# A change to a kernel

A Trainium2 kernel in raw Bass. Each change is traced through the code before it is run; then its result is given, and at the end why.

## The inputs

From the reference program:

~~~python
kernel_name = 'mk_adj_preln_d2_adj_64_abb032'
_drawn_inputs = setup_inputs
def setup_inputs(seed: int = 0):
    np.random.seed(seed)
    _w = jnp.asarray
    def _rec_inputs():
        import jax
        import jax.numpy as jnp
        _gk = jax.random.key(seed)
        x = -0.006082 + 1.001 * jax.random.normal(jax.random.fold_in(_gk, 1), (8192, 64), jnp.float32)
        _a = jax.random.bernoulli(jax.random.fold_in(_gk, 2), 0.000976562, (8192, 8192))
        _a = jnp.logical_or(_a, jnp.swapaxes(_a, -1, -2))
        _a = jnp.logical_or(_a, jnp.eye(8192, dtype=bool))
        adj = _a.astype(jnp.int32)
        return x, adj
    x, adj = _rec_inputs()
    def _L0_gnn_setup():
        import jax, jax.numpy as jnp
        import numpy as np
        ALPHA = 0.2
        NEG_INF = -9000000000000000.0
        key = jax.random.key(seed)
        k1, k2, k3, k4 = jax.random.split(key, 4)
        N, F_IN, F_OUT = (1024, 64, 64)
        h = jax.random.normal(k1, (N, F_IN), dtype=jnp.float32)
        adj = jax.random.randint(k2, (N, N), 0, 2, dtype=jnp.int32)
        lim_W = 1.414 * np.sqrt(6.0 / (F_IN + F_OUT))
        W = jax.random.uniform(k3, (F_IN, F_OUT), minval=-lim_W, maxval=lim_W, dtype=jnp.float32)
        lim_a = 1.414 * np.sqrt(6.0 / (2 * F_OUT + 1))
        a = jax.random.uniform(k4, (2 * F_OUT, 1), minval=-lim_a, maxval=lim_a, dtype=jnp.float32)
        return {'h': h, 'adj': adj, 'W': W, 'a': a}
    _L0_gnn_all = _L0_gnn_setup()
    _L0_gnn_in = {k: v for k, v in _L0_gnn_all.items() if k in ('W', 'a', )}
    del _L0_gnn_all
    def _L1_gnn_setup():
        import jax, jax.numpy as jnp
        import numpy as np
        N = 8192
        F_IN = 64
        F_OUT = 64
        ALPHA = 0.2
        NEG_INF = -9000000000000000.0
        key = jax.random.key(seed)
        k1, k2, k3, k4 = jax.random.split(key, 4)
        h = jax.random.normal(k1, (N, F_IN), dtype=jnp.float32)
        adj = jax.random.randint(k2, (N, N), 0, 2, dtype=jnp.int32)
        W = jax.random.normal(k3, (F_OUT, F_IN), dtype=jnp.float32) * (1.0 / np.sqrt(F_IN))
        a = jax.random.normal(k4, (2 * F_OUT,), dtype=jnp.float32) * (1.0 / np.sqrt(2 * F_OUT))
        return {'h': h, 'adj': adj, 'W': W, 'a': a}
    _L1_gnn_all = _L1_gnn_setup()
    _L1_gnn_in = {k: v for k, v in _L1_gnn_all.items() if k in ('W', 'a', )}
    del _L1_gnn_all
    return {
        "x": x,
        "adj": adj,
        "L0_gnn_W": _L0_gnn_in["W"],
        "L0_gnn_a": _L0_gnn_in["a"],
        "L1_gnn_W": _L1_gnn_in["W"],
        "L1_gnn_a": _L1_gnn_in["a"],
    }
def setup_inputs(seed=0):
    import zlib
    import numpy as np
    out = dict(_drawn_inputs(seed))
    spreads = {}
    factors = {}
    for name, (base, spread) in spreads.items():
        noise = np.random.default_rng([zlib.crc32(name.encode()), seed]).standard_normal(out[name].shape)
        drawn = base * np.exp(spread * noise) if base else spread * noise
        out[name] = jnp.asarray(drawn.astype(out[name].dtype))
    for name, factor in factors.items():
        out[name] = (out[name] * factor).astype(out[name].dtype)
    return out
~~~

## The kernel

This version passes the check below. Parts that the changes do not touch are left out, as marked.

~~~python
from contextlib import ExitStack
import numpy as np
import concourse.bass as bass
from concourse import mybir
ALU = mybir.AluOpType
ACT = mybir.ActivationFunctionType
AX = mybir.AxisListType
F32 = mybir.dt.float32
BF16 = mybir.dt.bfloat16
FP16 = mybir.dt.float16
FP8 = mybir.dt.float8e4
I32 = mybir.dt.int32
U16 = mybir.dt.uint16
U8 = mybir.dt.uint8
P = 128
LEAK = 0.2
EPS = 1e-5
BITS = 16
MARK = 0x40
MARKS = 0x4040
STEEP = 1e20
SPREAD = 12.0
TALL = 16.0
SEED = 2.0 ** -80
FAR = 1e30
def gat2_kernel(nc, x, adj, w0, a0, w1, a1, out):
    N, F = x.shape
    TILES = N // P
    GT = 4
    GROUP = GT * P
    GROUPS = N // GROUP
    GTS = (4, 8)
    LGROUPS = tuple(TILES // gt for gt in GTS)
    CTS = (8, 4)
    CHUNKS = tuple(TILES // ct for ct in CTS)
    UTS = (32, 16)
    UNPACKED = 2
    CPU = 4
    BLOCK = CTS[0] * GTS[0] * P
    LAYER = (0, LGROUPS[0] * CHUNKS[0])
    WPT = P // BITS
    LW = 1024
    LT = LW // P
    STEPS = N // LW
    GSTEPS = GT * STEPS
    PACE = GSTEPS // CHUNKS[0]
    AHEAD = 6 * PACE
    NAT = 8
    STAGES = 8
    OWN_BANKS = 2
    H = F + 1
    PARTS = 2
    PIECE = PARTS * H
    COLS = (0, PIECE, 2 * PIECE, 3 * PIECE)
    TOP = 2.0 ** 14
    QT = TILES // 4
    QB = QT // GT
    SB = 8
    SPLITS = TILES // SB
    TOG = 4
    EARLY = 3
    SPANS = (((0, 4),), ((0, EARLY), (EARLY, 4)))
    TURN = (0, 4)
    PROJ = (2, 6)
    ALL = 2 * GSTEPS
    FINISH = 6
# ... lines 67 to 69 left out
    def steps_at(c, limit):
        return [s for s in range(AHEAD + c * PACE, AHEAD + (c + 1) * PACE) if s < limit]
    def words_at(c, limit):
        done = [s + 1 for s in range(AHEAD + (c - 2) * PACE, AHEAD + (c - 1) * PACE) if (s + 1) % STEPS == 0]
        return [d // STEPS - 1 for d in done if d <= limit]
    def own_tiles(L, g, c):
        if L == 1:
            return int(c % 4 != 3 and not (isinstance(g, int) and g == 0 and c < 4))
        return int(c % 2 == 1 or (isinstance(g, int) and g >= GROUPS - 2))
# ... lines 79 to 91 left out
    def chunk(L, g, c):
        return g * CHUNKS[L] + (LAYER[L] + c)
    def where(L, r, e, side):
        if L == 0:
            return r, e
        q = 2 * r + e
        early = q < 3 * OWN_BANKS
        return q // 3 + (6 if early and side else 0), q % 3
    def last_in_bank(L, r, side):
        bank = where(L, r, 1, side)[0]
        return max(k for k in range(GTS[L]) if bank in (where(L, k, 0, side)[0], where(L, k, 1, side)[0]))
    with ExitStack() as ctx:
        def sb(name, shape, dt):
            return ctx.enter_context(nc.sbuf_tensor(name, shape, dt))
        def sem(name):
            return ctx.enter_context(nc.semaphore(name))
        x1 = nc.dram_tensor("x1_scratch", (N, F), F32)
        s_dram = nc.dram_tensor("s_scratch", (2, N), F32)
        d_dram = nc.dram_tensor("d_scratch", (2, N), F32)
        y_general = nc.dram_tensor("y_general", (2, N, F), F32)
        psum = ctx.enter_context(nc.psum_tensor("psum", [P, 8, 512], F32))
# ... lines 113 to 149 left out
        uv = sb("uv", [P, 2, TILES], F32)
# ... lines 151 to 163 left out
        def later(width):
            at[0] += width
            assert at[0] <= (STAGES + NAT) * LW // 2
            return stage_f[:, at[0] - width:at[0]]
# ... lines 168 to 172 left out
        sums_of = (sums0, sums1)
        total_of = (total0, total1)
        x_tiles = (x_tile0, x_tile1)
        y_tiles = (y_tile0, y_tile1)
        hneg_of = (hneg0, hneg1)
        th_of = (th0, th1)
        ex_of = (ex0, ex1)
        tmp_of = (tmp0, tmp1)
        rden_of = (rden0, rden1)
# ... lines 182 to 199 left out
        LC = 8
        vlow = toggle[:, :].bitcast(F32).rearrange("p (c j) -> p c j", j=LW)
        vhigh = work_f[:, TILES * F:2 * TILES * F].rearrange("p (c j) -> p c j", j=LW)
        scores = [vlow[:, c, :] if c < LC // 2 else vhigh[:, c - LC // 2, :] for c in range(LC)]
        nat = natural.rearrange("p s w -> p (s w)").bitcast(U8)
        adj_chunk = nat[:, 0:4 * LW].bitcast(I32)
        masked_d = nat[:, 0:4 * LW].bitcast(F32)
        d_row = nat[:, 4 * LW:8 * LW].bitcast(F32)
        leaked = d_row
# ... lines 209 to 211 left out
        chunk_max = small[:, 2 * P:2 * P + LC]
        chunk_sum = small[:, 2 * P + LC:2 * P + 2 * LC]
        col = [small[:, 3 * P + k:3 * P + k + 1] for k in range(6)]
        s_cur, row_max, row_leak, minus_max, row_sum, row_inv = col
# ... lines 216 to 256 left out
        chunk_used = sem("chunk_used")
        unpacked = sem("unpacked")
        anded = sem("anded")
        masks_ready = sem("masks_ready")
        bank_done = sem("bank_done")
        bank_free = sem("bank_free")
        sums_free = sem("sums_free")
        neg_ready = sem("neg_ready")
        tanh_ready = sem("tanh_ready")
        finish_step = sem("finish_step")
        y_ready = sem("y_ready")
        xt_in = sem("xt_in")
        y_stored = sem("y_stored")
        def pair(name):
            return [sem(f"{name}_{l}") for l in range(2)]
        unsafe_ready = sem("unsafe_ready")
        gen_d_turn = pair("gen_d_turn")
        gen_d_copied = pair("gen_d_copied")
        gen_d_stored = pair("gen_d_stored")
        gen_x_in = pair("gen_x_in")
        gen_in = pair("gen_in")
        gen_masked = pair("gen_masked")
        gen_scores = pair("gen_scores")
        gen_probs = pair("gen_probs")
        gen_turned = pair("gen_turned")
        gen_lhs = pair("gen_lhs")
        gen_mm = pair("gen_mm")
        gen_neg = pair("gen_neg")
        gen_tanh = pair("gen_tanh")
        gen_y = pair("gen_y")
        gen_y_stored = pair("gen_y_stored")
        gen_fixed = pair("gen_fixed")
        gen_step = pair("gen_step")
        def when_unsafe(eng, L, body):
            eng.wait_ge(unsafe_ready, L + 1)
            flag_value = eng.value_load(unsafe[0:1, L:L + 1], min_val=0, max_val=2)
            with eng.If(flag_value > 0):
                body()
        def settled(eng):
            eng.sem_inc(apart, 1)
        adj_t = adj.rearrange("(r p) (l w) -> r p l w", p=P, w=LW)
        block = ctx.enter_context(nc.Block())
        src_of = [x, x1[:, :]]
        dst_of = [x1[:, :], out]
        @block.sync
        def _(sp):
# ... lines 303 to 307 left out
            def load_x(L, q0, q1):
                src = src_of[L].rearrange("(t p) f -> p t f", p=P)
                for q in range(q0, q1):
                    sp.dma_start(xall[L][:, q * QT:(q + 1) * QT, :], src[:, q * QT:(q + 1) * QT, :]).then_inc(x_in[q], 16)
            def store_s(L):
                sp.wait_ge(s_copied, L + 1)
                sp.dma_start(s_dram[L].rearrange("(t p) -> t p", p=P), s_turned).then_inc(s_stored, 16)
                sp.wait_ge(s_stored, 16 * (L + 1))
            def move(L, g):
                gg = g + L * LGROUPS[0]
                gt = GTS[L]
                src = src_of[L].rearrange("(t p) f -> p t f", p=P)
                dst = dst_of[L].rearrange("(t p) f -> p t f", p=P)
                if not (isinstance(g, int) and gg == 0):
                    sp.wait_ge(finish_step, gg * FINISH)
                settled(sp)
                sp.dma_start(x_tiles[L][:, :, :], src[:, bass.ds(g * gt, gt), :]).then_inc(xt_in, 16)
                sp.wait_ge(y_ready, gg + 1)
                settled(sp)
                sp.dma_start(dst[:, bass.ds(g * gt, gt), :], y_tiles[L][:, :, :]).then_inc(y_stored, 16)
                sp.wait_ge(y_stored, (gg + 1) * 16)
                settled(sp)
            def load_row(L, g):
                gg = g + L * LGROUPS[0]
                rows = GTS[L] * P
                if not (isinstance(g, int) and g + L == 0):
                    sp.wait_ge(row_in, gg * 16)
                into = s_rows[L]
                sp.dma_start(into[:, g % 2, :] if isinstance(g, int) else into[:, bass.ds(g % 2, 1), :].rearrange("p o i -> p (o i)"),
                             s_dram[L:L + 1, bass.ds(g * rows, rows)].to_broadcast((P, rows))).then_inc(row_in, 16)
            def general(L):
                sp.wait_ge(gen_d_copied[L], 1)
                sp.dma_start(d_dram[L].rearrange("(t p) -> t p", p=P), d_turned).then_inc(gen_d_stored[L], 16)
                sp.wait_ge(gen_d_stored[L], 16)
                with sp.Fori(0, TILES) as r:
                    sp.dma_start(x_gen, src_of[L].rearrange("(t p) f -> t p f", p=P)[bass.ds(r, 1)]
                                 .rearrange("t p f -> (t p) f")).then_inc(gen_x_in[L], 16)
                    for c in range(LC):
                        sp.wait_ge(gen_masked[L], r * LC + (c + 1))
                        settled(sp)
                        sp.dma_start(adj_chunk, adj_t[bass.ds(r, 1), :, c, :].rearrange("r p w -> (r p) w")
                                     ).then_inc(gen_in[L], 16)
                        sp.dma_start(d_row, d_dram[L:L + 1, c * LW:(c + 1) * LW].to_broadcast((P, LW))
                                     ).then_inc(gen_in[L], 16)
                    sp.wait_ge(gen_y[L], r + 1)
                    settled(sp)
                    sp.dma_start(y_general[L].rearrange("(t p) f -> t p f", p=P)[bass.ds(r, 1)]
                                 .rearrange("t p f -> (t p) f"), y_gen).then_inc(gen_y_stored[L], 16)
                    sp.wait_ge(gen_y_stored[L], (r + 1) * 16)
                    settled(sp)
            def replace(L, q0, q1, nth):
                rows = slice(q0 * QT * P, q1 * QT * P)
                sp.dma_start(dst_of[L][rows, :], y_general[L][rows, :]).then_inc(gen_fixed[L], 16)
                sp.wait_ge(gen_fixed[L], 16 * nth)
            load_x(0, 0, 4)
# ... lines 363 to 368 left out
            with sp.Fori(2, GROUPS) as g:
                sp.wait_ge(masks_ready, (g - 1) * CHUNKS[0])
                settled(sp)
                load_row(0, g)
# ... lines 373 to 378 left out
            when_unsafe(sp, 0, lambda: replace(0, EARLY, 4, 2))
            load_x(1, EARLY, 4)
            store_s(1)
            when_unsafe(sp, 1, lambda: general(1))
            load_row(1, 0)
            load_row(1, 1)
            with sp.Fori(2, LGROUPS[1]) as g:
                sp.wait_ge(masks_ready, (g - 1) * CHUNKS[1] + LAYER[1])
                settled(sp)
                load_row(1, g)
                move(1, g - 2)
            move(1, LGROUPS[1] - 2)
            move(1, LGROUPS[1] - 1)
            when_unsafe(sp, 1, lambda: replace(1, 0, 4, 1))
        @block.scalar
        def _(act):
            act.sem_inc(stored, 2)
            act.sem_inc(bank_free, GT)
            def store_words(g, k):
                r = g * GT + k
                act.wait_ge(packed, (r + 1) * STEPS + NAT)
                settled(act)
                nc.scalar.copy(words[:, :, bass.ds(r * WPT, WPT)],
                               psum[:, 4 + k % 2, 0:TILES * WPT].rearrange("p (t w) -> p t w", t=TILES)
                               ).then_inc(stored, 1)
            def square_of(L, q):
                act.wait_ge(centred, 4 * L + q + 1)
                if L == 1 and q >= 2:
                    act.wait_ge(var_sums, 4 * L + q - 1)
                nc.scalar.activation(square[L][q], xall[L][:, q * QT:(q + 1) * QT, :], ACT.Square
                                     ).then_inc(squared, 1)
            def root(L, span):
                q0, q1 = SPANS[L][span]
                t = slice(q0 * QT, q1 * QT)
                act.wait_ge(var_ready, L + span + 1)
                nc.scalar.activation(std[:, t], var[:, t], ACT.Sqrt).then_inc(std_ready, 1)
            def rectify(L, b0, b1):
                for b in range(b0, b1):
                    act.wait_ge(turned, L * GROUPS + b + 1)
                    nc.scalar.activation(ht[:, b % 2, :], psum[:, TURN[L] + b % 2, 0:2 * P], ACT.Relu
                                         ).then_inc(ht_ready, 1)
                    if L == 0 and b % 8 == 7:
                        store_words(0, b // 8)
            def prepare(L):
                act.wait_ge(s_turn, L + 1)
                nc.scalar.copy(s_turned, psum[0:TILES, TURN[L], 0:P]).then_inc(s_copied, 1)
                act.wait_ge(exp_in, L + 1)
                nc.scalar.activation(dg[:, 0, :], sd[:, :, 1], ACT.Exp, bias=shift[:, 0:1])
                nc.scalar.activation(dg[:, 1, :], sd[:, :, 1], ACT.Exp, bias=shift[:, 1:2], scale=LEAK)
                nc.scalar.activation(uv[:, 0, :], zc[:, 2, :], ACT.Exp)
                nc.scalar.activation(uv[:, 1, :], zc[:, 3, :], ACT.Exp).then_inc(exp_ready, 1)
                when_unsafe(act, L, lambda: general(L))
                def round_off(i):
                    for k in range(2):
                        for e in range(2):
                            act.wait_ge(scaled[e], i * 2 + (L * SPLITS + k + 1))
                            settled(act)
                            nc.scalar.copy(parts[e][:, bass.ds((i * 2 + k) * SB, SB), 0, 0:F],
                                           rest[:, e, k, :, :]).then_inc(hi_ready[e], 1)
# ... lines 438 to 446 left out
            def general(L):
                act.wait_ge(gen_d_turn[L], 1)
                nc.scalar.copy(d_turned, psum[0:TILES, TURN[L] + 1, 0:P]).then_inc(gen_d_copied[L], 1)
                with act.Fori(0, TILES) as r:
                    for c in range(LC):
                        act.wait_ge(gen_scores[L], r * LC + (c + 1))
                        settled(act)
                        nc.scalar.activation(scores[c], scores[c], ACT.Exp, bias=minus_max).then_inc(gen_probs[L], 1)
                    for c in range(LC):
                        act.wait_ge(gen_turned[L], r * LC + (c + 1))
                        act.wait_ge(gen_mm[L], r * LC + (c + 1))
                        settled(act)
                        nc.scalar.copy(probs_t, psum[:, 0:2, :].rearrange("p b (t i) -> p (b t) i", i=P)
                                       ).then_inc(gen_lhs[L], 1)
                    act.wait_ge(gen_neg[L], r + 1)
                    settled(act)
                    nc.scalar.activation(th0[:, 0, :], hneg0[:, 0, :], ACT.Tanh, scale=0.5).then_inc(gen_tanh[L], 1)
                act.wait_ge(gen_y[L], TILES)
# ... lines 465 to 475 left out
            def take_sums(L, g, side):
                gt = GTS[L]
                act.wait_ge(sums_free, g + (L * LGROUPS[0] + 1))
                for r in range(gt):
                    last = last_in_bank(L, r, side)
                    if last < gt - 1:
                        act.wait_ge(bank_done, g * (gt - 1) + (L * LGROUPS[0] * (GTS[0] - 1) + last + 1))
                    else:
                        act.wait_ge(chunk_used, chunk(L, g, CHUNKS[L] - 1) + (TOG + 1))
                    settled(act)
                    for e in range(2):
                        bank, third = where(L, r, e, side)
                        ins = nc.scalar.activation(sums_of[L][:, r, PARTS * e:PARTS * (e + 1), :].rearrange("p k h -> p (k h)"),
                                                   psum[:, bank, COLS[third]:COLS[third + 1]], ACT.Copy,
                                                   scale=uv[:, e, bass.ds(g * GTS[L] + r, 1)])
                    ins.then_inc(bank_free, 1)
            def tanh(L, g):
                act.wait_ge(neg_ready, g + (L * LGROUPS[0] + 1))
                settled(act)
                nc.scalar.activation(th_of[L][:, :, :], hneg_of[L][:, :, :], ACT.Tanh, scale=0.5)
                nc.scalar.activation(ex_of[L][:, :, :], hneg_of[L][:, :, :], ACT.Exp).then_inc(tanh_ready, 1)
            def group(L, g, limit, first, side=0):
                act.wait_ge(row_in, (g + (L * LGROUPS[0] + 1)) * 16)
                for c in range(CHUNKS[L]):
                    signs(L, g, c)
                    if L == 0:
                        for k in words_at(c, limit):
                            store_words(g + 1, k)
                    if not first:
                        if L == 0 and c == 1:
                            take_sums(0, g - 1, 0)
                        if L == 0 and c == 5:
                            tanh(0, g - 1)
                        if L == 1 and c == 2:
                            take_sums(1, g - 1, 1 - side)
                        if L == 1 and c == 13:
                            tanh(1, g - 1)
# ... lines 513 to 528 left out
            root(1, 0)
            rectify(1, 0, (EARLY - 1) * QB)
            square_of(1, EARLY)
            rectify(1, (EARLY - 1) * QB, EARLY * QB)
            root(1, 1)
            rectify(1, EARLY * QB, GROUPS)
            prepare(1)
            group(1, 0, 0, True)
            with act.Fori(0, LGROUPS[1] // 2 - 1) as h:
                group(1, h * 2 + 1, 0, False, 1)
                group(1, h * 2 + 2, 0, False, 0)
            group(1, LGROUPS[1] - 1, 0, False, 1)
            take_sums(1, LGROUPS[1] - 1, 1)
            tanh(1, LGROUPS[1] - 1)
        @block.gpsimd
        def _(pool):
            nc.gpsimd.memset(ident[:, :], 0.0).then_inc(const_pool, 1)
            pool.wait_ge(const_pool, 1)
            nc.gpsimd.affine_select(out=ident[:, :], in_=ident[:, :], compare_op=ALU.not_equal, fill=1.0, base=0,
                                    pattern=[[-1, P]], channel_multiplier=1).then_inc(const_pool, 1)
            def load_adj(row_tile, first_step, steps=range(STEPS)):
                for s in steps:
                    slot = s % STAGES
                    pool.wait_ge(conv, first_step + (s + 1))
                    pool.dma_start(stage[:, slot, :], adj_t[bass.ds(row_tile, 1), :, s, :].rearrange("r p w -> (r p) w")
                                 ).then_inc(stage_in[slot], 16)
            def reduce_tops(L):
                pool.wait_ge(dmax_part, L + 1)
                nc.gpsimd.partition_all_reduce(top[:, :], tops[:, :], P,
                                               bass.bass_isa.ReduceOp.max).then_inc(dmax_ready, 1)
            pool.wait_ge(x_in[2], 16)
            for r in range(GT - 1):
                load_adj(r, r * STEPS)
            load_adj(GT - 1, (GT - 1) * STEPS, range(0, STEPS // 2))
            reduce_tops(0)
            load_adj(GT - 1, (GT - 1) * STEPS, range(STEPS // 2, STEPS))
            with pool.Fori(GT, TILES) as r:
                load_adj(r, r * STEPS)
            reduce_tops(1)
        @block.vector
        def _(dve):
# ... lines 570 to 575 left out
            def link(ins):
                links[0] += 1
                ins.then_inc(chain, 1)
                dve.wait_ge(chain, links[0])
# ... lines 580 to 602 left out
            def convert(eights, s):
                dve.wait_ge(stage_in[s % STAGES], (eights + (s // STAGES + 1)) * 16)
                dve.wait_ge(packed, eights * 8 + (s + 1))
                nc.vector.tensor_scalar(natural[:, s % NAT, :], stage[:, s % STAGES, :], 0.0, None,
                                        ALU.is_gt).then_inc(conv, 1)
            def centre(L, q):
                t = slice(q * QT, (q + 1) * QT)
                dve.wait_ge(x_in[q], 16 * (L + 1))
                link(nc.vector.tensor_reduce(mean[:, t], xall[L][:, t, :], AX.X, ALU.add))
                link(nc.vector.tensor_scalar(mean[:, t], mean[:, t], -1.0 / F, None, ALU.mult))
                nc.vector.tensor_tensor(xall[L][:, t, :], xall[L][:, t, :],
                                        mean[:, t].unsqueeze(2).to_broadcast((P, QT, F)),
                                        ALU.add).then_inc(centred, 1)
            def spread_of(L, q):
                t = slice(q * QT, (q + 1) * QT)
                dve.wait_ge(squared, 4 * L + q + 1)
                nc.vector.tensor_reduce(var[:, t], square[L][q], AX.X, ALU.add).then_inc(var_sums, 1)
            def variance(L, span):
                q0, q1 = SPANS[L][span]
                t = slice(q0 * QT, q1 * QT)
                dve.wait_ge(var_sums, 4 * L + q1)
                nc.vector.tensor_scalar(var[:, t], var[:, t], 1.0 / F, EPS, ALU.mult, ALU.add).then_inc(var_ready, 1)
            def invert_std(L, span):
                q0, q1 = SPANS[L][span]
                t = slice(q0 * QT, q1 * QT)
                dve.wait_ge(std_ready, L + span + 1)
                link(nc.vector.reciprocal(rstd[:, t], std[:, t]))
                link(nc.vector.tensor_tensor(newton[:, t], rstd[:, t], rstd[:, t], ALU.mult))
                link(nc.vector.tensor_tensor(newton[:, t], newton[:, t], var[:, t], ALU.mult))
                link(nc.vector.tensor_scalar(newton[:, t], newton[:, t], -0.5, 1.5, ALU.mult, ALU.add))
                link(nc.vector.tensor_tensor(rstd[:, t], rstd[:, t], newton[:, t], ALU.mult))
# ... lines 634 to 710 left out
            def plant(L, n):
                if n == 0:
                    dve.wait_ge(whmean_mm, L + 1)
                    nc.vector.tensor_reduce(seed[:, 0:F], psum[:, PROJ[L] + 1, 0:8 * F].rearrange("p (t f) -> p f t", t=8),
                                            AX.X, ALU.add).then_inc(seed_step, 1)
                else:
                    dve.wait_ge(seed_step, L * 8 + n)
                if n == 1:
                    nc.vector.tensor_scalar(seed[:, 0:F], seed[:, 0:F], SEED / N, None, ALU.mult).then_inc(seed_step, 1)
                if n in (2, 4, 6):
                    nc.vector.tensor_copy(seed_part[:, :], seed[:, :]).then_inc(seed_step, 1)
                if n == 3:
                    nc.vector.tensor_scalar(seed_sum[:, :], seed_part[:, :], ident[:, 0:1], None, ALU.mult)
                if n in (5, 7):
                    ins = nc.vector.scalar_tensor_tensor(seed_sum[:, :], seed_part[:, :], ident[:, n // 2 - 1:n // 2],
                                                         seed_sum[:, :], ALU.mult, ALU.add)
                    if n == 7:
                        ins.then_inc(seed_step, 1)
                if n in (3, 5):
                    nc.vector.tensor_tensor(seed[:, :], seed[:, :], seed_part[:, :], ALU.subtract).then_inc(seed_step, 1)
                if n == 8:
                    for k in range(3):
                        ins = nc.vector.tensor_copy(seed_w[:, COLS[k]:COLS[k] + H], seed_sum[:, :])
                    ins.then_inc(seed_ready, 1)
                    nc.vector.memset(seed[:, F:H], SEED)
            GEN_STEPS = 5 * LC + 6 + 3 * LC + 3 + 7
            def general(L):
                dve.sem_inc(gen_masked[L], 1)
                with dve.Fori(0, TILES) as r:
                    done = [0]
                    def link(ins):
                        done[0] += 1
                        ins.then_inc(gen_step[L], 1)
                        dve.wait_ge(gen_step[L], r * GEN_STEPS + done[0])
                    for c in range(LC):
                        dve.wait_ge(gen_in[L], r * (LC * 32) + (c + 1) * 32)
                        link(nc.vector.tensor_scalar(scores[c], adj_chunk, 0, None, ALU.is_gt))
                        link(nc.vector.tensor_tensor(masked_d, scores[c], d_row, ALU.mult))
                        link(nc.vector.tensor_scalar(scores[c], scores[c], FAR, -FAR, ALU.mult, ALU.add))
                        link(nc.vector.tensor_tensor(scores[c], scores[c], masked_d, ALU.add))
                        dve.sem_inc(gen_masked[L], 1)
                        link(nc.vector.tensor_reduce(chunk_max[:, c:c + 1], scores[c], AX.X, ALU.max))
                    link(nc.vector.tensor_copy(s_cur, sd[:, bass.ds(r, 1), 0]))
                    link(nc.vector.tensor_reduce(row_max, chunk_max, AX.X, ALU.max))
                    link(nc.vector.tensor_tensor(row_max, row_max, s_cur, ALU.add))
                    link(nc.vector.tensor_scalar(row_leak, row_max, LEAK, None, ALU.mult))
                    link(nc.vector.tensor_tensor(row_max, row_max, row_leak, ALU.max))
                    link(nc.vector.tensor_scalar(minus_max, row_max, -1.0, None, ALU.mult))
                    for c in range(LC):
                        link(nc.vector.tensor_scalar(scores[c], scores[c], s_cur, None, ALU.add))
                        link(nc.vector.tensor_scalar(leaked, scores[c], LEAK, None, ALU.mult))
                        link(nc.vector.tensor_tensor(scores[c], scores[c], leaked, ALU.max))
                        dve.sem_inc(gen_scores[L], 1)
                    for c in range(LC):
                        dve.wait_ge(gen_probs[L], r * LC + (c + 1))
                        ins = nc.vector.tensor_reduce(chunk_sum[:, c:c + 1], scores[c], AX.X, ALU.add)
                    link(ins)
                    link(nc.vector.tensor_reduce(row_sum, chunk_sum, AX.X, ALU.add))
                    link(nc.vector.reciprocal(row_inv, row_sum))
                    dve.wait_ge(gen_mm[L], (r + 1) * LC + 1)
                    link(nc.vector.tensor_scalar(y_gen, psum[:, 2, 0:F], row_inv, None, ALU.mult))
                    nc.vector.tensor_scalar(hneg0[:, 0, :], y_gen, 0.0, None, ALU.min).then_inc(gen_neg[L], 1)
                    dve.wait_ge(gen_tanh[L], r + 1)
                    link(nc.vector.tensor_scalar(hneg0[:, 0, :], th0[:, 0, :], -0.5, 0.5, ALU.mult, ALU.add))
                    link(nc.vector.reciprocal(hneg0[:, 0, :], hneg0[:, 0, :]))
                    link(nc.vector.tensor_tensor(hneg0[:, 0, :], hneg0[:, 0, :], th0[:, 0, :], ALU.mult))
                    link(nc.vector.tensor_scalar(y_gen, y_gen, 0.0, None, ALU.max))
                    link(nc.vector.tensor_tensor(y_gen, y_gen, hneg0[:, 0, :], ALU.add))
                    dve.wait_ge(gen_x_in[L], (r + 1) * 16)
                    link(nc.vector.tensor_tensor(y_gen, y_gen, x_gen, ALU.add))
                    dve.sem_inc(gen_y[L], 1)
                    assert done[0] == GEN_STEPS, done[0]
            def unpack(L, g, u):
                n = chunk(L, g, (u - 1) * CPU)
                if not (isinstance(g, int) and n <= 0):
                    dve.wait_ge(chunk_used, n + TOG)
                gt, ut = GTS[L], UTS[L]
                half = CPU * BLOCK
# ... lines 789 to 798 left out
            def own_signs(L, g, c):
                dve.wait_ge(chunk_used, chunk(L, g, c) + 1)
                dve.wait_ge(row_in, (g + (L * LGROUPS[0] + 1)) * 16)
                row = (s_rows[L][:, g % 2, :] if isinstance(g, int)
                       else s_rows[L][:, bass.ds(g % 2, 1), :].rearrange("p o i -> p (o i)"))
# ... lines 804 to 808 left out
            def masks(L, g, c, between):
# ... lines 810 to 819 left out
                if c % CPU == 0:
                    dve.wait_ge(unpacked, g * (CHUNKS[L] // CPU) + ((LAYER[L] + c) // CPU + 1))
                nc.vector.tensor_tensor(pos, edge, pos, ALU.bitwise_and).then_inc(anded, 1)
                between(1)
# ... lines 824 to 827 left out
                between(2)
            def finish(L, g, step):
                gg = g + L * LGROUPS[0]
                gt = GTS[L]
                before = gg * FINISH
                parts4, sum1, inv, h, hn = sums_of[L], total_of[L], rden_of[L], tmp_of[L], hneg_of[L]
                if step == 0:
                    dve.wait_ge(bank_free, g * gt + (L * TILES + gt + GT))
                    nc.vector.tensor_tensor(parts4[:, :, 0:2, :], parts4[:, :, 0:2, :], parts4[:, :, 2:4, :],
                                            ALU.add).then_inc(finish_step, 1)
                if step == 1:
                    dve.wait_ge(finish_step, before + 1)
                    nc.vector.tensor_tensor(sum1[:, :, :], parts4[:, :, 0, :], parts4[:, :, 1, :],
                                            ALU.add).then_inc(finish_step, 1)
                if step == 2:
                    dve.wait_ge(finish_step, before + 2)
                    dve.sem_inc(sums_free, 1)
                    nc.vector.reciprocal(inv[:, :, :], sum1[:, :, F:H]).then_inc(finish_step, 1)
                if step == 3:
                    dve.wait_ge(finish_step, before + 3)
                    nc.vector.tensor_tensor(h[:, :, :], sum1[:, :, 0:F], inv[:, :, :].to_broadcast((P, gt, F)),
                                            ALU.mult).then_inc(finish_step, 1)
                if step == 4:
                    dve.wait_ge(finish_step, before + 4)
                    nc.vector.tensor_scalar(hn[:, :, :], h[:, :, :], 0.0, None, ALU.min).then_inc(neg_ready, 1)
                if step == 5:
                    dve.wait_ge(tanh_ready, gg + 1)
                    nc.vector.scalar_tensor_tensor(hn[:, :, :], ex_of[L][:, :, :], 1.0, th_of[L][:, :, :], ALU.add,
                                                   ALU.mult).then_inc(finish_step, 1)
                if step == 6:
                    dve.wait_ge(xt_in, (gg + 1) * 16)
                    nc.vector.scalar_tensor_tensor(h[:, :, :], h[:, :, :], 0.0, x_tiles[L][:, :, :], ALU.max,
                                                   ALU.add).then_inc(finish_step, 1)
                if step == 7:
                    dve.wait_ge(finish_step, before + FINISH)
                    if not (isinstance(g, int) and gg == 0):
                        dve.wait_ge(y_stored, gg * 16)
                    nc.vector.tensor_tensor(y_tiles[L][:, :, :], hn[:, :, :], h[:, :, :], ALU.add).then_inc(y_ready, 1)
            def finish_between(L, g, c, k):
                if L == 0:
                    if c == 3:
                        finish(0, g, k)
                    if c == 4 and k < 2:
                        finish(0, g, 3 + k)
                    if c == 6 and k > 0:
                        finish(0, g, 4 + k)
                    if c == 7 and k == 0:
                        finish(0, g, 7)
                elif k == 1:
                    if 5 <= c < 10:
                        finish(1, g, c - 5)
                    if c == 11:
                        finish(1, g, 6)
                    if c == 14:
                        finish(1, g, 5)
                    if c == 15:
                        finish(1, g, 7)
            def group(L, g, limit, first):
                if L == 0:
                    dve.wait_ge(stored, g * GT + (GT + 2))
                for c in range(CHUNKS[L]):
                    if c % CPU == 0:
                        unpack(L, g, c // CPU)
                    def between(k):
                        if L == 0:
                            for s in steps_at(c, limit)[(0, 1, 2)[k]:(1, 2, PACE)[k]]:
                                convert((g + 1) * (GSTEPS // 8), s)
                        if not first:
                            finish_between(L, g - 1, c, k)
                    masks(L, g, c, between)
# ... lines 898 to 929 left out
            for i in range(EARLY - 1):
                take_wh(1, i)
            centre(1, EARLY)
            take_wh(1, EARLY - 1)
            spread_of(1, EARLY)
            variance(1, 1)
            invert_std(1, 1)
            take_wh(1, EARLY)
            prepare(1)
            group(1, 0, 0, True)
            with dve.Fori(1, LGROUPS[1]) as g:
                group(1, g, 0, False)
            for step in (0, 1, 2, 3, 4, 6, 5, 7):
                finish(1, LGROUPS[1] - 1, step)
        @block.tensor
        def _(pe):
            pe.sem_inc(packed, NAT)
            pe.sem_inc(chunk_used, TOG)
            def constants():
                pe.wait_ge(const_in, 96)
                pe.wait_ge(const_pool, 2)
                for l in range(2):
                    ins = nc.tensor.transpose(psum[0:F, 0, l * F:(l + 1) * F], wrow[:, l, :], ident[0:F, 0:F])
                ins.then_inc(const_pe, 1)
                pe.wait_ge(const_dve, 3)
                nc.tensor.matmul(psum[0:F, 1, 0:2], wcol[:, 0, :], acol[:, 0, :], start=True, stop=True)
# ... lines 956 to 959 left out
            def pack(g, s):
                step = g * GSTEPS + s
                k = s // STEPS
                pe.wait_ge(conv, step + (STAGES + 1))
                if s % STEPS == 0:
                    pe.wait_ge(stored, g * GT + k + 1)
# ... lines 966 to 973 left out
                def turn(b):
                    if b % QB == 0:
                        pe.wait_ge(centred, 4 * L + b // QB + 1)
                    for j in range(GT // 2):
                        t = b * GT + 2 * j
                        ins = nc.tensor.transpose(psum[:, TURN[L] + b % 2, j * P:(j + 1) * P],
                                                  xall[L][:, t:t + 2, :].rearrange("p t f -> p (t f)"), ident[:, :])
                    ins.then_inc(turned, 1)
                def project(b):
                    pe.wait_ge(ht_ready, L * GROUPS + b + 1)
                    pe.wait_ge(wh_free, L * GROUPS + b + 1)
                    for j in range(GT // 2):
                        ins = nc.tensor.matmul(psum[:, PROJ[L] + b % 2, j * 2 * (F + 2):(j + 1) * 2 * (F + 2)],
                                               ht[:, b % 2, j * P:(j + 1) * P],
                                               waug[:, L, :, :].rearrange("p k f -> p (k f)"),
                                               start=True, stop=True)
                    ins.then_inc(wh_mm, 1)
# ... lines 991 to 1018 left out
            def general(L):
                nc.tensor.transpose(psum[0:TILES, TURN[L] + 1, 0:P], sd[:, :, 1], ident[:, :]).then_inc(gen_d_turn[L], 1)
                pe.sem_inc(gen_mm[L], 1)
                with pe.Fori(0, TILES) as r:
                    for c in range(LC):
                        pe.wait_ge(gen_probs[L], r * LC + (c + 1))
                        settled(pe)
                        for k in range(LT):
                            ins = nc.tensor.transpose(psum[:, k // 4, (k % 4) * P:(k % 4 + 1) * P],
                                                      scores[c][:, k * P:(k + 1) * P], ident[:, :])
                        ins.then_inc(gen_turned[L], 1)
                        pe.wait_ge(gen_lhs[L], r * LC + (c + 1))
                        settled(pe)
                        for k in range(LT):
                            t = c * LT + k
                            ins = nc.tensor.matmul(psum[:, 2, 0:F], probs_t[:, k, :], wh[:, t, :],
                                                   start=t == 0, stop=t == TILES - 1)
                        ins.then_inc(gen_mm[L], 1)
# ... lines 1037 to 1050 left out
            def group(L, g, limit, side=0):
                for c in range(CHUNKS[L]):
                    n = chunk(L, g, c)
                    if L == 0:
                        for s in steps_at(c, limit)[:2]:
                            pack(g + 1, s)
                    pe.wait_ge(masks_ready, n + 1)
                    settled(pe)
                    for r in range(GTS[L]):
                        if c == 0:
                            seed_bank(L, g, r, side)
                        for j in range(CTS[L]):
                            t = c * CTS[L] + j
                            for e, mask in ((0, tog[L][:, c % TOG, j, r * P:(r + 1) * P]),
                                            (1, bits[L][:, (c // CPU) % UNPACKED, (c % CPU) * CTS[L] + j, r * P:(r + 1) * P])):
                                bank, third = where(L, r, e, side)
                                ins = nc.tensor.matmul(psum[:, bank, COLS[third]:COLS[third + 1]], mask.bitcast(FP8),
                                                       parts[e][:, t, :, :].rearrange("p k h -> p (k h)"),
                                                       start=False, stop=(c == CHUNKS[L] - 1 and j == CTS[L] - 1),
                                                       skip_group_check=True)
                        if c == CHUNKS[L] - 1 and r < GTS[L] - 1:
                            ins.then_inc(bank_done, 1)
                    ins.then_inc(chunk_used, 1)
                    if L == 0:
                        for s in steps_at(c, limit)[2:]:
                            pack(g + 1, s)
# ... lines 1077 to 1093 left out
_INS = ["x", "adj", "L0_gnn_W", "L0_gnn_a", "L1_gnn_W", "L1_gnn_a"]
def kernel(**inputs):
# ... lines 1096 to 1100 left out
    for name in _INS:
        a = np.ascontiguousarray(inputs[name])
        arrays[f"in_{name}_dram"] = a
        args.append(nc.dram_tensor(f"in_{name}_dram", a.shape, _mybir.dt.from_np(a.dtype), kind="ExternalInput").ap())
    args.append(nc.dram_tensor("out_dram", inputs["x"].shape, _mybir.dt.float32, kind="ExternalOutput").ap())
# ... lines 1106 to 1109 left out
~~~

## The check

Each version is built for the chip and then run in the instruction-level simulator with its race detector on. The run must end, and the outputs must be finite and agree with the reference within bounds. A version can fail by a data race, a semaphore race, a deadlock, NaN or inf, wrong values, a read of memory that it has not written, or a refusal by the build. The simulator fills memory that was never written with NaN and refuses most reads of bytes that still belong to an earlier tile.

## Change 1, to the kernel above

~~~diff
--- before.py
+++ after.py
@@ -267,6 +267,12 @@
         y_ready = sem("y_ready")
         xt_in = sem("xt_in")
         y_stored = sem("y_stored")
+        tail_act = sem("tail_act")
+        tail_dve = sem("tail_dve")
+        tail_step = sem("tail_step")
+        tail_neg = sem("tail_neg")
+        tail_tanh = sem("tail_tanh")
+        tail_y = sem("tail_y")
         def pair(name):
             return [sem(f"{name}_{l}") for l in range(2)]
         unsafe_ready = sem("unsafe_ready")
@@ -287,6 +293,20 @@
         gen_y_stored = pair("gen_y_stored")
         gen_fixed = pair("gen_fixed")
         gen_step = pair("gen_step")
+        LAST = LGROUPS[1] - 1
+        TAIL = GTS[1] // 2
+        TAIL_ACT = [q for q in range(2 * GTS[1]) if q // 3 % 2 == 0]
+        TAIL_DVE = [q for q in range(2 * GTS[1]) if q // 3 % 2 == 1]
+        def tail_sums(q):
+            return sums_of[1][:, q // 2, PARTS * (q % 2):PARTS * (q % 2 + 1), :].rearrange("p k h -> p (k h)")
+        def tail_factor(q):
+            return uv[:, q % 2, LAST * GTS[1] + q // 2:LAST * GTS[1] + q // 2 + 1]
+        def tail_row_done(eng, r):
+            last = last_in_bank(1, r, 1)
+            if last < GTS[1] - 1:
+                eng.wait_ge(bank_done, LAST * (GTS[1] - 1) + (LGROUPS[0] * (GTS[0] - 1) + last + 1))
+            else:
+                eng.wait_ge(chunk_used, chunk(1, LAST, CHUNKS[1] - 1) + (TOG + 1))
         def when_unsafe(eng, L, body):
             eng.wait_ge(unsafe_ready, L + 1)
             flag_value = eng.value_load(unsafe[0:1, L:L + 1], min_val=0, max_val=2)
@@ -388,7 +408,15 @@
                 load_row(1, g)
                 move(1, g - 2)
             move(1, LGROUPS[1] - 2)
-            move(1, LGROUPS[1] - 1)
+            sp.wait_ge(finish_step, (LGROUPS[0] + LAST) * FINISH)
+            sp.dma_start(x_tiles[1][:, :, :], src_of[1].rearrange("(t p) f -> p t f", p=P)[:, LAST * GTS[1]:TILES, :]
+                         ).then_inc(xt_in, 16)
+            for h in range(2):
+                t0 = LAST * GTS[1] + h * TAIL
+                sp.wait_ge(tail_y, h + 1)
+                sp.dma_start(dst_of[1].rearrange("(t p) f -> p t f", p=P)[:, t0:t0 + TAIL, :],
+                             y_tiles[1][:, h * TAIL:(h + 1) * TAIL, :]).then_inc(y_stored, 16)
+            sp.wait_ge(y_stored, (LGROUPS[0] + LAST + 2) * 16)
             when_unsafe(sp, 1, lambda: replace(1, 0, 4, 1))
         @block.scalar
         def _(act):
@@ -538,8 +566,17 @@
                 group(1, h * 2 + 1, 0, False, 1)
                 group(1, h * 2 + 2, 0, False, 0)
             group(1, LGROUPS[1] - 1, 0, False, 1)
-            take_sums(1, LGROUPS[1] - 1, 1)
-            tanh(1, LGROUPS[1] - 1)
+            act.wait_ge(sums_free, LAST + (LGROUPS[0] + 1))
+            for q in TAIL_ACT:
+                tail_row_done(act, q // 2)
+                bank, third = where(1, q // 2, q % 2, 1)
+                nc.scalar.activation(tail_sums(q), psum[:, bank, COLS[third]:COLS[third + 1]], ACT.Copy,
+                                     scale=tail_factor(q)).then_inc(tail_act, 1)
+            for h in range(2):
+                rows = slice(h * TAIL, (h + 1) * TAIL)
+                act.wait_ge(tail_neg, h + 1)
+                nc.scalar.activation(th_of[1][:, rows, :], hneg_of[1][:, rows, :], ACT.Tanh, scale=0.5)
+                nc.scalar.activation(ex_of[1][:, rows, :], hneg_of[1][:, rows, :], ACT.Exp).then_inc(tail_tanh, 1)
         @block.gpsimd
         def _(pool):
             nc.gpsimd.memset(ident[:, :], 0.0).then_inc(const_pool, 1)
@@ -733,38 +770,53 @@
                         ins = nc.vector.tensor_copy(seed_w[:, COLS[k]:COLS[k] + H], seed_sum[:, :])
                     ins.then_inc(seed_ready, 1)
                     nc.vector.memset(seed[:, F:H], SEED)
-            GEN_STEPS = 5 * LC + 6 + 3 * LC + 3 + 7
+            GEN_STEPS = 5 * LC + 6 + 3 * LC + LC + 2 + 7
+            HALF = LC // 2
             def general(L):
                 dve.sem_inc(gen_masked[L], 1)
                 with dve.Fori(0, TILES) as r:
                     done = [0]
-                    def link(ins):
+                    def link(ins, rolled=0):
                         done[0] += 1
                         ins.then_inc(gen_step[L], 1)
-                        dve.wait_ge(gen_step[L], r * GEN_STEPS + done[0])
-                    for c in range(LC):
-                        dve.wait_ge(gen_in[L], r * (LC * 32) + (c + 1) * 32)
-                        link(nc.vector.tensor_scalar(scores[c], adj_chunk, 0, None, ALU.is_gt))
-                        link(nc.vector.tensor_tensor(masked_d, scores[c], d_row, ALU.mult))
-                        link(nc.vector.tensor_scalar(scores[c], scores[c], FAR, -FAR, ALU.mult, ALU.add))
-                        link(nc.vector.tensor_tensor(scores[c], scores[c], masked_d, ALU.add))
-                        dve.sem_inc(gen_masked[L], 1)
-                        link(nc.vector.tensor_reduce(chunk_max[:, c:c + 1], scores[c], AX.X, ALU.max))
+                        dve.wait_ge(gen_step[L], rolled + (r * GEN_STEPS + done[0]))
+                    def quarter_of(region, c):
+                        return region[:, bass.ds(c, 1), :].rearrange("p o j -> p (o j)")
+                    for half, region in enumerate((vlow, vhigh)):
+                        settled(dve)
+                        with dve.Fori(0, HALF) as c:
+                            score = quarter_of(region, c)
+                            dve.wait_ge(gen_in[L], r * (LC * 32) + (c * 32 + (half * HALF + 1) * 32))
+                            link(nc.vector.tensor_scalar(score, adj_chunk, 0, None, ALU.is_gt), c * 5)
+                            link(nc.vector.tensor_tensor(masked_d, score, d_row, ALU.mult), c * 5)
+                            link(nc.vector.tensor_scalar(score, score, FAR, -FAR, ALU.mult, ALU.add), c * 5)
+                            link(nc.vector.tensor_tensor(score, score, masked_d, ALU.add), c * 5)
+                            dve.sem_inc(gen_masked[L], 1)
+                            link(nc.vector.tensor_reduce(chunk_max[:, bass.ds(c + half * HALF, 1)], score, AX.X, ALU.max),
+                                 c * 5)
+                        done[0] += 5 * (HALF - 1)
                     link(nc.vector.tensor_copy(s_cur, sd[:, bass.ds(r, 1), 0]))
                     link(nc.vector.tensor_reduce(row_max, chunk_max, AX.X, ALU.max))
                     link(nc.vector.tensor_tensor(row_max, row_max, s_cur, ALU.add))
                     link(nc.vector.tensor_scalar(row_leak, row_max, LEAK, None, ALU.mult))
                     link(nc.vector.tensor_tensor(row_max, row_max, row_leak, ALU.max))
                     link(nc.vector.tensor_scalar(minus_max, row_max, -1.0, None, ALU.mult))
-                    for c in range(LC):
-                        link(nc.vector.tensor_scalar(scores[c], scores[c], s_cur, None, ALU.add))
-                        link(nc.vector.tensor_scalar(leaked, scores[c], LEAK, None, ALU.mult))
-                        link(nc.vector.tensor_tensor(scores[c], scores[c], leaked, ALU.max))
-                        dve.sem_inc(gen_scores[L], 1)
-                    for c in range(LC):
-                        dve.wait_ge(gen_probs[L], r * LC + (c + 1))
-                        ins = nc.vector.tensor_reduce(chunk_sum[:, c:c + 1], scores[c], AX.X, ALU.add)
-                    link(ins)
+                    for half, region in enumerate((vlow, vhigh)):
+                        settled(dve)
+                        with dve.Fori(0, HALF) as c:
+                            score = quarter_of(region, c)
+                            link(nc.vector.tensor_scalar(score, score, s_cur, None, ALU.add), c * 3)
+                            link(nc.vector.tensor_scalar(leaked, score, LEAK, None, ALU.mult), c * 3)
+                            link(nc.vector.tensor_tensor(score, score, leaked, ALU.max), c * 3)
+                            dve.sem_inc(gen_scores[L], 1)
+                        done[0] += 3 * (HALF - 1)
+                    for half, region in enumerate((vlow, vhigh)):
+                        settled(dve)
+                        with dve.Fori(0, HALF) as c:
+                            dve.wait_ge(gen_probs[L], r * LC + (c + half * HALF + 1))
+                            link(nc.vector.tensor_reduce(chunk_sum[:, bass.ds(c + half * HALF, 1)], quarter_of(region, c),
+                                                         AX.X, ALU.add), c)
+                        done[0] += HALF - 1
                     link(nc.vector.tensor_reduce(row_sum, chunk_sum, AX.X, ALU.add))
                     link(nc.vector.reciprocal(row_inv, row_sum))
                     dve.wait_ge(gen_mm[L], (r + 1) * LC + 1)
@@ -863,6 +915,50 @@
                     if not (isinstance(g, int) and gg == 0):
                         dve.wait_ge(y_stored, gg * 16)
                     nc.vector.tensor_tensor(y_tiles[L][:, :, :], hn[:, :, :], h[:, :, :], ALU.add).then_inc(y_ready, 1)
+            tail_order = []
+            def tail_rows(h):
+                for q in TAIL_DVE:
+                    if q // GTS[1] == h:
+                        tail_row_done(dve, q // 2)
+                        bank, third = where(1, q // 2, q % 2, 1)
+                        nc.vector.tensor_scalar(tail_sums(q), psum[:, bank, COLS[third]:COLS[third + 1]], tail_factor(q), None,
+                                                ALU.mult).then_inc(tail_dve, 1)
+            def tail(h, step):
+                rows = slice(h * TAIL, (h + 1) * TAIL)
+                parts4, sum1, inv, ht1, hn = (sums_of[1][:, rows], total_of[1][:, rows], rden_of[1][:, rows], tmp_of[1][:, rows],
+                                              hneg_of[1][:, rows])
+                def counts(ins):
+                    tail_order.append((h, step))
+                    ins.then_inc(tail_step, 1)
+                def wait_step(k):
+                    dve.wait_ge(tail_step, tail_order.index((h, k)) + 1)
+                if step == 0:
+                    dve.wait_ge(tail_act, sum(q // GTS[1] <= h for q in TAIL_ACT))
+                    dve.wait_ge(tail_dve, sum(q // GTS[1] <= h for q in TAIL_DVE))
+                    counts(nc.vector.tensor_tensor(parts4[:, :, 0:2, :], parts4[:, :, 0:2, :], parts4[:, :, 2:4, :], ALU.add))
+                if step == 1:
+                    wait_step(0)
+                    counts(nc.vector.tensor_tensor(sum1, parts4[:, :, 0, :], parts4[:, :, 1, :], ALU.add))
+                if step == 2:
+                    wait_step(1)
+                    counts(nc.vector.reciprocal(inv, sum1[:, :, F:H]))
+                if step == 3:
+                    wait_step(2)
+                    counts(nc.vector.tensor_tensor(ht1, sum1[:, :, 0:F], inv.to_broadcast((P, TAIL, F)), ALU.mult))
+                if step == 4:
+                    wait_step(3)
+                    nc.vector.tensor_scalar(hn, ht1, 0.0, None, ALU.min).then_inc(tail_neg, 1)
+                if step == 5:
+                    dve.wait_ge(xt_in, (LGROUPS[0] + LGROUPS[1]) * 16)
+                    counts(nc.vector.scalar_tensor_tensor(ht1, ht1, 0.0, x_tiles[1][:, rows, :], ALU.max, ALU.add))
+                if step == 6:
+                    dve.wait_ge(tail_tanh, h + 1)
+                    counts(nc.vector.scalar_tensor_tensor(hn, ex_of[1][:, rows, :], 1.0, th_of[1][:, rows, :], ALU.add,
+                                                          ALU.mult))
+                if step == 7:
+                    wait_step(6)
+                    dve.wait_ge(y_stored, (LGROUPS[0] + LAST) * 16)
+                    nc.vector.tensor_tensor(y_tiles[1][:, rows, :], hn, ht1, ALU.add).then_inc(tail_y, 1)
             def finish_between(L, g, c, k):
                 if L == 0:
                     if c == 3:
@@ -939,8 +1035,19 @@
             group(1, 0, 0, True)
             with dve.Fori(1, LGROUPS[1]) as g:
                 group(1, g, 0, False)
-            for step in (0, 1, 2, 3, 4, 6, 5, 7):
-                finish(1, LGROUPS[1] - 1, step)
+            dve.wait_ge(sums_free, LAST + (LGROUPS[0] + 1))
+            tail_rows(0)
+            for step in range(2):
+                tail(0, step)
+            tail_rows(1)
+            for step in range(2, 5):
+                tail(0, step)
+                tail(1, step - 2)
+            for step in range(5, 8):
+                tail(1, step - 2)
+                tail(0, step)
+            for step in range(6, 8):
+                tail(1, step)
         @block.tensor
         def _(pe):
             pe.sem_inc(packed, NAT)
~~~

### Trace

1. The hunks, in order.
- Six new semaphores `tail_*`.
- `LAST` = 7, `TAIL` = 4, `TAIL_ACT`, `TAIL_DVE`, and helpers touching `sums_of[1]`, `uv`, `bank_done`, `chunk_used`.
- Sync: the last `move` becomes one `x_tiles[1]` load and two half stores (`finish_step`, `xt_in`, `tail_y`, `y_stored`).
- Scalar: the last `take_sums` and `tanh` become nine PSUM copies and two half Tanh/Exp pairs.
- Vector `general`: chunk loops rolled into `Fori`, `GEN_STEPS` changed.
- Vector `tail_rows` and `tail`: PSUM reads into `sums_of[1]`, finish in halves.
- Vector: the new call order.

2. Numbers. TILES = 64, LGROUPS = (16, 8), CHUNKS = (8, 16), LAYER[1] = 128. With side 1, `where` gives q 0-2 bank 6, 3-5 bank 7, 6-8 bank 2, 9-11 bank 3, 12-14 bank 4, 15 bank 5. TAIL_ACT = 0,1,2,6,7,8,12,13,14 (banks 6, 2, 4). TAIL_DVE = 3,4,5,9,10,11,15 (banks 7, 3, 5). Can ScalarE and VectorE read one bank together? The Trainium skill, "PSUM — Partial Sum Buffer", says any two engines on one bank and quadrant collide, reads included. The two bank sets are disjoint, and the 16 values of q are each covered once.

3. Reads against TensorE writes. `last_in_bank(1, r, 1)` takes the bank of `where(L, r, 1, side)`, q = 2r+1:
- r=0: bank 6, last 1. r=1: bank 7, last 2. r=2: bank 7, last 2. r=3: bank 2, last 4.
- r=4: bank 3, last 5. r=5: last 5. r=6: bank 4, last 7. r=7: bank 5, last 7.
Is the e=0 bank covered when it differs? q=2 (bank 6, last writer row 1) waits for row 2; q=8 (bank 2, last writer row 4) waits for row 5; q=14 waits on `chunk_used`. The e=0 bank always finishes no later. The wait value is 7·7 + 48 + last + 1 = 98 + last; `bank_done` stands at 48 + 49 = 97 before the group, so row r brings 98 + r. `chunk_used` ≥ 7·16 + 128 + 15 + 5 = 260, which is 4 + 256 chunks, the final count. These close.

4. Writes to `sums_of[1]` over group 6's reads. Both engines wait `sums_free` ≥ 24, the value of the old `take_sums(1, 7)`: 7 + 16 + 1. VectorE's own increment comes in finish step 2, after `dve.wait_ge(finish_step, before + 2)`, so steps 0 and 1 of group 6 have completed. `uv` was written by ScalarE in `prepare`, then rescaled in place by VectorE after its wait on `exp_ready` in the left-out vector `prepare`, where the `link` on the next VectorE instruction covers that write for the new VectorE read. A printed chain exists too: finish step 0 waits `bank_free`, raised by later ScalarE activations on a FIFO queue.

5. `tail` step 0. h=0 covers rows 0-3, q 0-7. `tail_act` ≥ 5 (q 0,1,2,6,7), `tail_dve` ≥ 3 (q 3,4,5). h=1: `tail_act` ≥ 9, `tail_dve` ≥ 7. ScalarE writes q=8 into row 4, outside h=0's rows. Each semaphore has one incrementing engine.

6. Issue order of `tail`, with `tail_step` counts: (0,0)=1, (0,1)=2, `tail_rows(1)`, (0,2)=3, (1,0)=4, (0,3)=5, (1,1)=6, (0,4) uncounted, (1,2)=7, (1,3)=8, (0,5)=9, (1,4) uncounted, (0,6)=10, (1,5)=11, (0,7) uncounted, (1,6)=12, (1,7). Every `tail_order.index` lookup names an earlier entry, so tracing raises nothing. Read-after-write waits: steps 1-4 wait on the preceding step of their half. (0,7) waits 10, which covers (0,5)=9; (1,7) waits 12, covering 11. Step 6 waits `tail_tanh`, attached to the Exp that follows the Tanh.

7. Step 5 overwrites `ht1`, which step 4 reads, and reads step 3's `ht1`. Its only wait is `xt_in`. The read is covered: step 4's `wait_step(3)` was passed earlier on the same queue. Is the write ordered behind step 4's read? For h=0 the sequence is (0,4), (1,2), (1,3), (0,5). (1,3) waits `tail_step` ≥ 7, the completion of (1,2), which follows (0,4) on a queue that the PSUM page calls strict FIFO. For h=1 it is (1,4), (0,6), (1,5). (0,6) waits `tail_tanh` ≥ 1, which depends on `tail_neg` ≥ 1 only, so no wait names (1,4)'s completion. What remains is one in-order datapath, a write after a read, with (0,6) between them. The Trainium skill, "VectorE: DVE Perf Modes", warns about same-engine read-after-write and says one intervening op removes that hazard; here the later op overwrites what the earlier one reads. This is the thinnest ordering of the change.

8. Reuse of group 6's buffers. (0,3) overwrites `tmp`, read by `finish(1, 6, 7)` at c=15; `wait_step(2)` waits on later VectorE instructions. (0,4) overwrites `hneg`, whose ScalarE readers finished at `tanh_ready`, awaited in finish step 5. ScalarE's tail Tanh overwrites `th`, read by finish step 5; `tail_neg` comes from a later VectorE instruction. All three are ordered.

9. Sync. `finish_step` ≥ 23·6 = 138 equals the old `gg * FINISH`, with gg = 23. `xt_in` reaches 24·16 = 384, the step 5 wait. `y_stored` is 368 after `move(1, 6)`. Step 7 waits ≥ 368. Can (1,7)'s wait be met by different increments? The first half store may raise the value above 368 before that wait, but that store follows sync's own wait for 368 in `move`, and (0,7) has already passed the same wait. The final wait is 25·16 = 400 = 368 + 32, the full total of both stores, so partial counts cannot meet it. The stores cover tiles 56-59 and 60-63. Of the increments dropped with the old code, `bank_free`, `neg_ready`, `tanh_ready`, `y_ready` and `finish_step` had waiters only in the removed last-group calls among the printed lines.

10. Deadlock. ScalarE: nine copies, then `tail_neg` 1, then 2. VectorE's (1,0) needs `tail_act` 9, which needs TensorE and `sums_free` ≥ 24, a wait that VectorE has itself passed before; (1,4) precedes (0,6). No cycle forms.

11. `general` counts. GEN_STEPS = 40 + 6 + 24 + 8 + 2 + 7 = 87. `done`: 5 + 15 twice = 40; 46; 3 + 9 twice = 70; 1 + 3 twice = 78; 80; seven more links = 87, so the assert holds. Half 0, c=3, fifth link waits 15 + 5 = 20; half 1, c=0 starts at 21. `gen_in`: half 1, c=3 gives 96 + 160 = 256. `gen_probs`: half 1, c=0 gives 5. `vlow[c]` and `vhigh[c]` match `scores`. This code runs only under `when_unsafe`, yet it is built. The nested `Fori` adds two-register wait values; each loop follows a `settled(dve)`. On register limits the Trainium skill does not say.

12. Operands. The new `tensor_scalar` has one fp32 PSUM input, an SBUF pointer scalar `[P, 1]` and an SBUF output of 130 columns, all legal on VectorE. No SBUF or PSUM is added. The arithmetic is the old multiply by `uv` and the old finish sequence.

13. Weighing. No fault certain on every schedule was found: banks are disjoint, counts match, values are unchanged. The riskiest new accesses are VectorE's PSUM reads beside ScalarE's, closed by `q // 3 % 2` in `TAIL_ACT` and `TAIL_DVE` with `tail_row_done`, and (1,5)'s overwrite of `ht1`, resting on VectorE queue order. Behind these stands a possible refusal of the nested loops at build. The version should pass.

Verdict before the run: it passes the check (chance of passing: 70 in 100).

### Result

The version passed the check. It also gave the right result on a Trainium2 chip.

## Why change 1 passed

A near version failed with a data race:

~~~text
PsumBankConflict: PSUM bank conflict (core 0): Activation READ(psum) and the earlier DVE READ(psum) both use PSUM bank 6, partitions 0-31, and nothing orders them: the earlier instruction is DVE instruction #2200 and engine Activation is only synchronized with DVE instructions through #2199.
[cut]
~~~

From that version to this one (the hunks that bear on the fault; 4 others are left out):

~~~diff
--- before.py
+++ after.py
@@ -296,4 +296,10 @@
         LAST = LGROUPS[1] - 1
         TAIL = GTS[1] // 2
+        TAIL_ACT = [q for q in range(2 * GTS[1]) if q // 3 % 2 == 0]
+        TAIL_DVE = [q for q in range(2 * GTS[1]) if q // 3 % 2 == 1]
+        def tail_sums(q):
+            return sums_of[1][:, q // 2, PARTS * (q % 2):PARTS * (q % 2 + 1), :].rearrange("p k h -> p (k h)")
+        def tail_factor(q):
+            return uv[:, q % 2, LAST * GTS[1] + q // 2:LAST * GTS[1] + q // 2 + 1]
         def tail_row_done(eng, r):
             last = last_in_bank(1, r, 1)
@@ -562,10 +568,9 @@
             group(1, LGROUPS[1] - 1, 0, False, 1)
             act.wait_ge(sums_free, LAST + (LGROUPS[0] + 1))
-            for r in range(GTS[1]):
-                tail_row_done(act, r)
-                bank, third = where(1, r, 0, 1)
-                nc.scalar.activation(sums_of[1][:, r, 0:PARTS, :].rearrange("p k h -> p (k h)"),
-                                     psum[:, bank, COLS[third]:COLS[third + 1]], ACT.Copy,
-                                     scale=uv[:, 0, LAST * GTS[1] + r:LAST * GTS[1] + r + 1]).then_inc(tail_act, 1)
+            for q in TAIL_ACT:
+                tail_row_done(act, q // 2)
+                bank, third = where(1, q // 2, q % 2, 1)
+                nc.scalar.activation(tail_sums(q), psum[:, bank, COLS[third]:COLS[third + 1]], ACT.Copy,
+                                     scale=tail_factor(q)).then_inc(tail_act, 1)
             for h in range(2):
                 rows = slice(h * TAIL, (h + 1) * TAIL)
@@ -910,11 +918,10 @@
             tail_order = []
             def tail_rows(h):
-                for r in range(h * TAIL, (h + 1) * TAIL):
-                    tail_row_done(dve, r)
-                    bank, third = where(1, r, 1, 1)
-                    nc.vector.tensor_scalar(sums_of[1][:, r, PARTS:2 * PARTS, :].rearrange("p k h -> p (k h)"),
-                                            psum[:, bank, COLS[third]:COLS[third + 1]],
-                                            uv[:, 1, LAST * GTS[1] + r:LAST * GTS[1] + r + 1], None, ALU.mult
-                                            ).then_inc(tail_dve, 1)
+                for q in TAIL_DVE:
+                    if q // GTS[1] == h:
+                        tail_row_done(dve, q // 2)
+                        bank, third = where(1, q // 2, q % 2, 1)
+                        nc.vector.tensor_scalar(tail_sums(q), psum[:, bank, COLS[third]:COLS[third + 1]], tail_factor(q), None,
+                                                ALU.mult).then_inc(tail_dve, 1)
             def tail(h, step):
                 rows = slice(h * TAIL, (h + 1) * TAIL)
~~~

The weakest place is the last group's PSUM drain, now shared by ScalarE and VectorE; the earlier `take_sums` read both `e` pieces on ScalarE alone. The Trainium skill, "PSUM — Partial Sum Buffer", states the rule: two engines on one bank and quadrant at once collide, read against read and on disjoint columns too. The message applies the same rule.

`where` packs three pieces per bank (`q // 3`, `q % 3`); with side 1 the banks for q 0-2, 3-5, 6-8, 9-11, 12-14, 15 are 6, 7, 2, 3, 4, 5. The split by `q // 3 % 2` in `TAIL_ACT` and `TAIL_DVE` hands out whole banks: ScalarE reads 6, 2, 4 and VectorE reads 7, 3, 5. `tail_row_done` holds each read until TensorE has finished that bank.

The near version split by `e`: ScalarE took `where(1, r, 0, 1)`, VectorE `where(1, r, 1, 1)`. At r = 0 these are q = 0 and q = 1, both in bank 6, and both engines are released by the same `bank_done` ≥ 99 with no wait on each other. The message names a DVE read (#2200) and an Activation read of bank 6, likely q = 1 against q = 0 or q = 2.

The trace in hindsight. Step 2 decided it: the bank sets 6, 2, 4 and 7, 3, 5 are disjoint, and the near version failed where they overlapped. The result settles the build doubt of steps 11 and 13: the nested `Fori` loops were accepted. Step 7's overwrite of `ht1` by (1,5) raised no race in the simulator, and the chip run gave the right result. The waits of the rolled `general` are not shown to have run; the build met only its assert on `GEN_STEPS`. Step 4 named the left-out vector `prepare` but closed on a printed chain; step 9's list of waiters covered printed lines, with `seed_bank` left out.

To carry over. When a PSUM drain is divided between ScalarE and VectorE, list the bank of every piece and check that each bank goes to one engine, or that a semaphore orders the two. Disjoint columns of one bank do not keep two readers apart.
